# A change to a kernel

A Trainium2 kernel in Tile. Each change is traced through the code before it is run; then its result is given, and at the end why.

## The inputs

The reference program's inputs, by name, type and shape:

~~~text
L0_attn_x: float32 [4, 512, 128]
L0_attn_W_dq: float32 [64, 128]
L0_attn_W_uq: float32 [128, 64]
L0_attn_W_dkv: float32 [64, 128]
L0_attn_W_uk: float32 [128, 64]
L0_attn_W_uv: float32 [128, 64]
L0_attn_W_o: float32 [128, 128]
L0_ffn_router_w: float32 [128, 8]
L0_ffn_w0_kernel: float32 [8, 128, 688]
L0_ffn_w1_kernel: float32 [8, 128, 688]
L0_ffn_wo_kernel: float32 [8, 688, 128]
L1_attn_Wq: float32 [128, 128]
L1_attn_Wk: float32 [128, 128]
L1_attn_Wv: float32 [128, 128]
L1_attn_Wo: float32 [128, 128]
L1_attn_bo: float32 [128]
L1_ffn_Wr1: float32 [128, 32]
L1_ffn_br1: float32 [32]
L1_ffn_Wr2: float32 [32, 8]
L1_ffn_br2: float32 [8]
L1_ffn_Ws1: float32 [128, 512]
L1_ffn_bs1: float32 [512]
L1_ffn_Ws2: float32 [512, 128]
L1_ffn_bs2: float32 [128]
L1_ffn_We1: float32 [8, 128, 512]
L1_ffn_be1: float32 [8, 512]
L1_ffn_We2: float32 [8, 512, 128]
L1_ffn_be2: float32 [8, 128]
~~~

## The kernel

This version passes the check below. Parts that the changes do not touch are left out, as marked.

~~~python
import math
from types import SimpleNamespace
from contextlib import ExitStack
import concourse.bass as bass
import concourse.tile as tile
from concourse import mybir
from concourse.masks import make_identity
from concourse._compat import with_exitstack
F32 = mybir.dt.float32
F32R = mybir.dt.float32r
BF16 = mybir.dt.bfloat16
U32 = mybir.dt.uint32
I32 = mybir.dt.int32
AF = mybir.ActivationFunctionType
ALU = mybir.AluOpType
AX = mybir.AxisListType
P = 128
B, T, C = 4, 512, 128
NQ = T // P
NH, HD = 16, 8
NBLK = 4
SCALE = 1.0 / math.sqrt(HD)
EPS = 1e-5
NE = 8
BIG = 1e30
MASKED = -(2.0**100)
WHOLE = 1.5 * 2.0**23
NG = 4
CAP = 64
SLOTS = NG * CAP
H = 688
NHC = 6
TAIL = H - 5 * P
LAG = 2
I = 512
NIC = I // P
LOW = C // 4
NT = 2 * NQ
NBK = 2 * NT + NE - 1
ORDER = "mmmmmmmaaaaaaaaaa"
HT = 5
def bc(ap, axis, shape):
    return ap.unsqueeze(axis).to_broadcast(shape)
def merge(*streams):
    live = []
    for n, (gen, marks) in enumerate(streams):
        live.append([marks[0][0], n, 0, gen, marks])
    while live:
        it = min(live, key=lambda x: x[:2])
        _, n, k, gen, marks = it
        try:
            next(gen)
        except StopIteration:
            live.remove(it)
            continue
        k += 1
        if k == marks[-1][1] and len(marks[-1]) > 2:
            live.remove(it)
            continue
        for (t0, k0, *_), (t1, k1, *_) in zip(marks, marks[1:]):
            if k <= k1 or (t1, k1) == marks[-1][0:2]:
                it[0] = t0 + (t1 - t0) * (k - k0) / (k1 - k0)
                break
        it[2] = k
@with_exitstack
def macaron_kernel(
    ctx: ExitStack,
    tc: tile.TileContext,
    x_in,
# ... lines 70 to 97 left out
):
    nc = tc.nc
    const = ctx.enter_context(tc.tile_pool(name="const", bufs=1))
    ln = ctx.enter_context(tc.tile_pool(name="ln", bufs=2))
    dram = ctx.enter_context(tc.tile_pool(name="dram", bufs=1, space=bass.MemoryType.DRAM))
    pl = SimpleNamespace()
    def open_pool(stack, name, side="left", psum=False, bufs=1):
        with tc.using_default_side(side):
            kw = {"space": bass.MemoryType.PSUM} if psum else {}
            pool = stack.enter_context(tc.tile_pool(name=name, bufs=bufs, reuse_waits="tile", **kw))
        setattr(pl, name, pool)
    def big_tile(name):
        return pl.big.tile([P, 2, 512], F32, tag="big", name=name)
    def acc_tile(name):
        return pl.acc.tile([P, 512], F32, tag="acc", name=name)
    def raw(ap):
        return ap.bitcast(F32)
# ... lines 115 to 117 left out
    for b in range(B):
        xb = const.tile([P, NQ, C], F32, tag=f"x{b}", name=f"x{b}")
        nc.sync.dma_start(out=xb, in_=x_v[b])
        xs.append(xb)
    rw = const.tile([P, NE], F32, tag="rw", name="rw")
    nc.scalar.dma_start(out=rw, in_=router_w)
    ident = const.tile([P, P], F32, tag="ident", name="ident")
    make_identity(nc, ident)
    ident_h = const.tile([P, P], BF16, tag="ident_h", name="ident_h")
    nc.vector.tensor_copy(ident_h, ident)
    ones_h = const.tile([P, P], BF16, tag="ones_h", name="ones_h")
    nc.vector.memset(ones_h, 1.0)
    upper_h = const.tile([P, P], BF16, tag="upper_h", name="upper_h")
    neg_h = const.tile([P, P], BF16, tag="neg_h", name="neg_h")
    with tc.tile_pool(name="masks", bufs=1) as mp:
        m = mp.tile([P, P], F32, tag="m", name="m_upper")
        nc.gpsimd.memset(m, 1.0)
        nc.gpsimd.affine_select(
            out=m, in_=m, pattern=[[1, P]], compare_op=ALU.is_gt, fill=0.0, base=0, channel_multiplier=-1
        )
        nc.vector.tensor_copy(upper_h, m)
        m = mp.tile([P, P], F32, tag="m2", name="m_neg")
        nc.gpsimd.memset(m, 0.0)
        nc.gpsimd.affine_select(
            out=m, in_=m, pattern=[[-1, P]], compare_op=ALU.is_ge, fill=MASKED, base=0, channel_multiplier=1
        )
        nc.vector.tensor_copy(neg_h, m)
    iota_c = const.tile([P, CAP], F32, tag="iota_c", name="iota_c")
    nc.gpsimd.iota(
        iota_c, pattern=[[1, CAP]], base=0, channel_multiplier=0, allow_small_or_imprecise_dtypes=True
    )
    iota_m = const.tile([P, NE], F32, tag="iota_m", name="iota_m")
    nc.gpsimd.iota(
        iota_m, pattern=[[1, NE]], base=-NE, channel_multiplier=0, allow_small_or_imprecise_dtypes=True
    )
    base_r = const.tile([P, 2 * NG, NE], F32, tag="base_r", name="base_r")
# ... lines 154 to 160 left out
    mhalf = const.tile([P, NQ], F32, tag="mhalf", name="mhalf")
    nc.gpsimd.memset(mhalf, -0.5)
    def load(ap, rows, cols, name):
        t = const.tile([rows, cols], F32, tag=name, name=name)
        nc.scalar.dma_start(out=t, in_=ap)
        return t
    wr1 = load(Wr1, C, LOW, "wr1")
    br1_t = load(br1.rearrange("(p o) -> p o", o=1), LOW, 1, "br1")
    wr2 = const.tile([LOW + 1, NE], F32, tag="wr2", name="wr2")
    nc.scalar.dma_start(out=wr2[0:LOW, :], in_=Wr2)
    nc.scalar.dma_start(out=wr2[LOW : LOW + 1, :], in_=br2.rearrange("(o e) -> o e", o=1))
    b1 = const.tile([P, NE + 1, NIC], F32, tag="b1", name="b1")
    wqk0 = [const.tile([P, 2, C], F32R, tag=f"wqk0_{k}", name=f"wqk0_{k}") for k in range(2)]
    wv0 = const.tile([P, C], F32, tag="wv0", name="wv0")
    wqkv1 = const.tile([P, 3, C], F32, tag="wqkv1", name="wqkv1")
    wo1 = const.tile([P, C], F32, tag="wo1", name="wo1")
    def layernorm(b, name, pool=None):
        st = ln.tile([P, NQ, 6], F32, tag="st", name=f"st_{name}")
        mv = ln.tile([P, NQ, 2], F32, tag="mv", name=f"mv_{name}")
        for t in range(NQ):
            nc.vector.bn_stats(st[:, t, :], xs[b][:, t, :])
            nc.vector.bn_aggr(mv[:, t, :], st[:, t, :])
        var = ln.tile([P, NQ], F32, tag="var", name=f"var_{name}")
        nc.vector.tensor_scalar(var, mv[:, :, 1], EPS, None, ALU.add)
        rstd = ln.tile([P, NQ], F32, tag="rstd", name=f"rstd_{name}")
        nc.gpsimd.tensor_tensor(rstd, var, mhalf, ALU.pow)
        xn = (pool or ln).tile([P, NQ, C], F32, tag="xn", name=f"xn_{name}")
        for t in range(NQ):
            nc.vector.tensor_scalar(
                xn[:, t, :], xs[b][:, t, :], mv[:, t, 0:1], rstd[:, t : t + 1], ALU.subtract, ALU.mult
            )
        return xn
    def transpose_batch(src, name, ps=None):
        ps = acc_tile(f"pst_{name}") if ps is None else ps
        for t in range(NQ):
            nc.tensor.transpose(ps[:, t * P : (t + 1) * P], src[:, t, :], ident)
        return ps
    def split(dst_hi, dst_lo, src, hi_engine="act", lo_engine="dve"):
        if hi_engine == "act":
            nc.scalar.copy(dst_hi, src)
        else:
            nc.vector.tensor_copy(dst_hi, src)
        eng = nc.vector if lo_engine == "dve" else nc.gpsimd
        eng.tensor_tensor(dst_lo, src, raw(dst_hi), ALU.subtract)
    def product3(ps, w_hi, w_lo, x_hi, x_lo, start=True, stop=True):
        nc.tensor.matmul(ps, lhsT=w_hi, rhs=x_hi, start=start, stop=False)
        nc.tensor.matmul(ps, lhsT=w_hi, rhs=x_lo, start=False, stop=False)
        nc.tensor.matmul(ps, lhsT=w_lo, rhs=x_hi, start=False, stop=stop)
    def top2(lg, n, m1, m2, pool, name, again):
        shape = [P, n, NE]
        places = bc(iota_m, 1, shape)
        def tmp(tag, last=NE):
            return pool.tile([P, n, last], F32, tag=tag, name=f"{tag}_{name}")
# ... lines 214 to 240 left out
    def halves(h):
        return (2 * h, 2 * h + 1)
    def layer0():
        def wide(name, dt=F32R):
            return pl.u8.tile([P, 4 * T], dt, tag="u8", name=name)
        def row(name, dt=F32):
            return pl.u2.tile([P, T], dt, tag="u2", name=name)
        def arow(name, dt=F32):
            return pl.ua.tile([P, T], dt, tag="ua", name=name)
        def load_w(e, name):
            r = pl.wr.tile([P, 11 * P], F32, tag="wr", name=f"wr_{name}_{e}")
            tail = r[:, 10 * P : 11 * P].rearrange("p (u c) -> p u c", u=2)
            nc.gpsimd.memset(tail[:, :, TAIL:64], 0.0)
            for u, w in enumerate((w0_kernel, w1_kernel)):
                nc.sync.dma_start(out=r[:, 5 * u * P : 5 * (u + 1) * P], in_=w[e][:, 0 : 5 * P])
                nc.sync.dma_start(out=tail[:, u, 0:TAIL], in_=w[e][:, 5 * P : H])
            w = pl.ws.tile([P, 2, 11, P], F32R, tag="ws", name=f"ws_{name}_{e}")
            dst = w.rearrange("p s k c -> p s (k c)")
            split(dst[:, 0, :], dst[:, 1, :], r)
            return w
        zero = const.tile([P, NH], F32, tag="zero", name="zero")
        nc.vector.memset(zero, 0.0)
        def small_weights():
            def loaded(ap, rows, cols, name):
                t = row(name)[0:rows, 0:cols]
                nc.scalar.dma_start(out=t, in_=ap)
                return t
            def transposed(t, rows, cols, name):
                ps = acc_tile(f"ps_{name}")
                nc.tensor.transpose(ps[0:cols, 0:rows], t, ident[0:rows, 0:rows])
                return ps[0:cols, 0:rows]
            def product(lhsT, rhs, m, n, name, keep=True):
                ps = acc_tile(f"ps_{name}")
                nc.tensor.matmul(ps[0:m, 0:n], lhsT=lhsT, rhs=rhs, start=True, stop=True)
                return kept(ps[0:m, 0:n], m, n, name) if keep else ps[0:m, 0:n]
            def kept(ps, m, n, name):
                t = row(name)[0:m, 0:n]
                nc.vector.tensor_copy(t, ps)
                return t
            R = 64
# ... lines 281 to 313 left out
        def f0_prep(r, h, st):
            name = f"f0_{r}{h}"
            n = 2 * NG
            lg = pl.rt.tile([P, 2, NG, NE], F32, tag="lg", name=f"lg_{name}")
# ... lines 318 to 339 left out
            m12 = pl.rt.tile([P, 2, NG, 2, NE], BF16, tag="m12", name=f"m12_{name}")
# ... lines 341 to 344 left out
            W = NG * 2 * NE
# ... lines 346 to 354 left out
            def tmp(tag):
                return pl.rt.tile([P, n, NE], F32, tag=tag, name=f"{tag}_{name}")
# ... lines 357 to 359 left out
            first_n = pl.rt.tile([P, NG, NE], F32, tag="first_n", name=f"first_n_{name}")
# ... lines 361 to 401 left out
            idx = pl.rt.tile([P, n, 2], U32, tag="idx", bufs=2, name=f"idx_{name}")
            gate = pl.rt.tile([P, n, 2], F32, tag="gate", bufs=2, name=f"gate_{name}")
            rowf = pl.rt.tile([P, n, 2], F32, tag="rowf", name=f"rowf_{name}")
# ... lines 405 to 413 left out
        def f0_main(r, h, st):
            name = f"f0_{r}{h}"
            eo_d = dram.tile([NE * SLOTS, C], F32, tag=f"eo{r}{h}", name=f"eo_{name}")
            st["eo"] = eo_d
            def hidden(e, m, w):
                x_hi, x_lo = (st["xe"][e // 4][:, s, e % 4, :] for s in range(2))
                hT = row(f"hT_{name}_{e}_{m}").rearrange("p (k c) -> p k c", k=2)
                ps = big_tile(f"ps_h_{name}_{e}_{m}").rearrange("p u (k c) -> p u k c", k=2)
                parts = [(u, k, 5 * u + 2 * m + k) for u in range(2) for k in range(2) if 2 * m + k < 5]
                if m == 2:
                    parts.append((0, 1, 10))
                for u, k, at in parts:
                    product3(ps[:, u, k, :], w[:, 0, at, :], w[:, 1, at, :], x_hi, x_lo)
                gl = row(f"gl_{name}_{e}_{m}").rearrange("p (k c) -> p k c", k=2)
                nc.scalar.activation(gl, ps[:, 0], AF.Gelu_apprx_tanh)
                if m < 2:
                    nc.vector.tensor_tensor(hT, gl, ps[:, 1], ALU.mult)
                else:
                    nc.vector.tensor_tensor(hT[:, 0, :], gl[:, 0, :], ps[:, 1, 0, :], ALU.mult)
                    nc.vector.tensor_tensor(
                        hT[0:TAIL, 1, :], gl[0:TAIL, 1, :], ps[64 : 64 + TAIL, 0, 1, :], ALU.mult
                    )
                return hT
            def load_wo(e):
                wo = pl.fw.tile([P, NHC, C], F32, tag="wo", name=f"wo_{name}_{e}")
                full = (NHC - 1) * P
                nc.sync.dma_start(
                    out=wo[:, 0 : NHC - 1, :], in_=wo_kernel[e, 0:full, :].rearrange("(k p) c -> p k c", p=P)
                )
                nc.sync.dma_start(out=wo[0:TAIL, NHC - 1, :], in_=wo_kernel[e, full:H, :])
                return wo
            def outputs(e, m, hT, wo, ps):
                for s in range(2):
                    for k in range(2 * m, 2 * m + 2):
                        K = P if k < NHC - 1 else TAIL
                        nc.tensor.matmul(
                            ps[:, s * C : (s + 1) * C],
                            lhsT=hT[0:K, k % 2, s * P : (s + 1) * P],
                            rhs=wo[0:K, k, :],
                            start=(s == 0 and k == 0),
                            stop=(s == 1 and k == NHC - 1),
                        )
                if m == 2:
                    eo = pl.fw.tile([P, 2, C], F32, tag="eo", name=f"eo_{name}_{e}")
                    nc.scalar.copy(eo.rearrange("p s c -> p (s c)"), ps[:, 0 : 2 * C])
                    nc.sync.dma_start(
                        out=eo_d[e * SLOTS : (e + 1) * SLOTS, :].rearrange("(s p) c -> p s c", p=P), in_=eo
                    )
            waiting = []
            ws_of = {}
            for e in range(NE):
# ... lines 465 to 468 left out
                for m in range(3):
# ... lines 470 to 472 left out
                    if m == 0 and e + 1 < NE:
                        ws_of[e + 1] = load_w(e + 1, name)
                    if len(waiting) > LAG:
                        outputs(*waiting.pop(0))
                    yield
            for it in waiting:
                outputs(*it)
                yield
        def f0_tail(r, h, st):
            name = f"f0_{r}{h}"
            for t in range(2 * NQ):
                i = (t % 2) * NG + t // 2
                y = pl.fw.tile([P, 2, C], F32, tag="y2", bufs=2, name=f"y2_{name}_{t}")
# ... lines 486 to 499 left out
        stacks = [
            [dram.tile([NH * 32, T], F32, tag=f"stack{k}{u}", name=f"stack{k}{u}") for u in range(2)]
            for k in range(2)
        ]
        for k in range(2):
# ... lines 505 to 507 left out
            else:
                one = const.tile([P, 1], F32, tag="row1", name="row1")
# ... lines 510 to 519 left out
        for k in range(2):
            va = pl.attc.tile([P, NQ, NH * 9 + 24], F32, tag=f"va{k}", name=f"va{k}")
# ... lines 522 to 524 left out
        mp = pl.attc.tile([P, NQ, 4, 32], F32R, tag="mpad", name="mpad")
# ... lines 526 to 558 left out
        def att_load(b, blk, st):
            both = []
            for k in range(2):
                t = arow(f"s{k}_{b}_{blk}", F32R)
                nc.gpsimd.dma_start(out=t, in_=stacks[k][b % 2][blk * P : (blk + 1) * P, :])
                both.append(t)
            st[blk] = both
        def quadrant(i):
            return slice(32 * i, 32 * i + 32)
        def maxima(b, blk, st):
            q, k = st[blk]
            name = f"m_{b}_{blk}"
            mneg = pl.att.tile([P, NQ, 4], F32, tag="mneg", name=f"mneg_{name}")
# ... lines 572 to 604 left out
        def attend(b, blk, st):
# ... lines 606 to 610 left out
            def scores(kcs, pair):
# ... lines 612 to 625 left out
                es = pl.att.tile([P, 2, T], F32, tag="es", bufs=4, name=f"es_{name}_{kcs[0]}_{pair}")
# ... lines 627 to 639 left out
            def values(kcs, es):
                for kc in kcs:
                    q0 = kc * P
                    for i in range(4):
                        at = 9 * (4 * blk + i)
                        nc.tensor.matmul(
                            po[quadrant(i), q0:T],
                            lhsT=va[:, kc, at : at + 32],
                            rhs=es[i // 2][:, i % 2, at_of[kc] : at_of[kc] + T - q0],
                            start=(kc == 0),
                            stop=(kc == NQ - 1),
                        )
# ... lines 652 to 669 left out
            rec = pl.att.tile([P, NQ, 4, 1], F32, tag="rec", name=f"rec_{name}")
            nc.vector.reciprocal(rec, pv[:, :, :, 0:1])
            y = pl.att.tile([P, NQ, 32], F32, tag="y", name=f"y_{name}")
# ... lines 673 to 709 left out
    def layer1():
        WB = I + NIC
        def bank(tag, name):
            pool, tag, bufs = psum_of[tag]
            return getattr(pl, pool).tile([P, 512], F32, tag=tag, bufs=bufs, name=name)
        def iota(shape, pattern, base, mult, tag):
            t = pl.p1.tile(shape, F32, tag=tag, name=tag)
            nc.gpsimd.iota(
                t, pattern=pattern, base=base, channel_multiplier=mult, allow_small_or_imprecise_dtypes=True
            )
            return t
# ... lines 721 to 724 left out
        tiles = iota([P, NT, 2], [[1, NT], [0, 2]], 0, 0, "tiles")
        which = iota([P, NT, 2], [[0, NT], [1, 2]], 1, 0, "which")
        spare_p = iota([P, NBK], [[P, NBK]], (NT - NBK) * P, 1, "spare_p")
        below = pl.p1.tile([P, NE, NE], F32, tag="below", name="below")
# ... lines 729 to 739 left out
        def l1_setup():
            w1_d = dram.tile([NE, P, WB], F32, tag="w1_d", name="w1_d")
# ... lines 742 to 745 left out
            w2 = pl.m1c.tile([P, NE + 1, NIC, C], F32, tag="w2", name="w2")
            wsh = pl.m1c.tile([P, 2, I], F32R, tag="wsh", name="wsh")
            wsr = pl.u2.tile([P, I], F32, tag="u2", name="wsr")
# ... lines 749 to 753 left out
            b2 = pl.m1c.tile([NE + 1, C], F32, tag="b2", name="b2")
            bsr = pl.m1c.tile([NE + 1, C], F32, tag="bsr", name="bsr")
# ... lines 756 to 760 left out
            b2p = pl.m1c.tile([3, NE + 1, C], BF16, tag="b2p", name="b2p")
            for k in range(3):
                bh = pl.m1c.tile([NE + 1, C], BF16, tag=f"bh{k}", name=f"bh{k}")
# ... lines 764 to 769 left out
        def f1_prep(n, h, st):
            name = f"f1_{n}{h}"
            lg = pl.p1.tile([P, NT, NE], F32, tag="lg", name=f"lg_{name}")
            xn_d = dram.tile([NT * P, C], F32, tag=f"xn{n}{h}", name=f"xn_{name}")
            st["xnT"] = []
            for i, b in enumerate(halves(h)):
# ... lines 776 to 781 left out
                xnT = pl.p1.tile([P, T], F32, tag="xnT", bufs=4, name=f"xnT_{name}_{i}")
# ... lines 783 to 786 left out
                rT = pl.p1.tile([LOW + 1, T], F32, tag="rT", name=f"rT_{name}_{i}")
                nc.gpsimd.memset(rT[LOW : LOW + 1, :], 1.0)
                nc.scalar.activation(rT[0:LOW, :], ps[0:LOW, :], AF.Relu, bias=br1_t)
                ps = bank("r", f"ps_r2_{name}_{i}")
# ... lines 791 to 802 left out
            m12 = pl.p1.tile([P, NT, 2, NE], BF16, tag="m12", name=f"m12_{name}")
            m1, m2 = m12[:, :, 0, :], m12[:, :, 1, :]
            prob = top2(lg, NT, m1, m2, pl.p1, name, again=False)
            yield
            W = NT * 2 * NE
# ... lines 808 to 824 left out
            total = pl.p1.tile([P, NE, 1], F32, tag="total", name=f"total_{name}")
# ... lines 826 to 828 left out
            sq = pl.p1.tile([P, NE, NE], F32, tag="sq", name=f"sq_{name}")
# ... lines 830 to 832 left out
            nblk = pl.p1.tile([P, NE], F32, tag="nblk", name=f"nblk_{name}")
            nc.vector.tensor_reduce(nblk.unsqueeze(2), sq, AX.X, ALU.add)
            nc.vector.tensor_tensor(sq, below, bc(nblk, 1, [P, NE, NE]), ALU.mult)
            ahead = pl.p1.tile([P, NE], F32, tag="ahead", name=f"ahead_{name}")
            nc.vector.tensor_reduce(ahead.unsqueeze(2), sq, AX.X, ALU.add)
            of = pl.p1.tile([1, NBK, NE], BF16, tag="of", name=f"of_{name}")
            nc.vector.tensor_tensor(
                of, bc(step_p[0:1, :], 2, [1, NBK, NE]), bc(ahead[0:1, :], 1, [1, NBK, NE]), ALU.is_ge
            )
            be = pl.p1.tile([1, NBK, 1], F32, tag="be", name=f"be_{name}")
            nc.vector.tensor_reduce(be, of, AX.X, ALU.add)
            bei = pl.p1.tile([1, NBK], I32, tag="bei", bufs=2, name=f"bei_{name}")
            nc.vector.tensor_scalar(bei.unsqueeze(2), be, 1.0, None, ALU.subtract)
            st["be"] = bei
            yield
            pos = pl.p1.tile([P, NT * 2, NE], F32, tag="pos", name=f"pos_{name}")
# ... lines 849 to 855 left out
            rowf = pl.p1.tile([P, NT * 2, 1], F32, tag="rowf", name=f"rowf_{name}")
            nc.vector.tensor_reduce(rowf, pos, AX.X, ALU.add)
            blk = pl.p1.tile([P, NT * 2, 1], F32, tag="blk", name=f"blk_{name}")
            nc.vector.tensor_scalar(blk, rowf, 0.5 - P / 2, 1.0 / P, ALU.add, ALU.mult)
            nc.vector.tensor_scalar(blk, blk, WHOLE, None, ALU.add)
            nc.vector.tensor_scalar(blk, blk, WHOLE, None, ALU.subtract)
            place = pl.p1.tile([P, NT * 2, 1], F32, tag="place", name=f"place_{name}")
            nc.vector.scalar_tensor_tensor(place, blk, -float(P), rowf, ALU.mult, ALU.add)
            yield
            shape = [P, NT * 2, NBK]
            a = pl.p1.tile(shape, BF16, tag="a", name=f"a_{name}")
            nc.vector.tensor_tensor(a, blk.to_broadcast(shape), bc(iota_b, 1, shape), ALU.is_equal)
            a2 = pl.p1.tile([P, NT * 2, 3, NBK], BF16, tag="a2", name=f"a2_{name}")
            nc.vector.tensor_scalar(a2[:, :, 0, :], a, part, None, ALU.mult)
            for u, what in enumerate((tiles, which)):
                nc.vector.tensor_tensor(
                    a2[:, :, 1 + u, :], a, what.rearrange("p t s -> p (t s)").unsqueeze(2).to_broadcast(shape), ALU.mult
                )
            r = pl.p1.tile([P, NT * 2, P], BF16, tag="r", name=f"r_{name}")
            shape = [P, NT, P]
            for k in range(2):
                nc.vector.tensor_tensor(
                    r[:, k * NT : (k + 1) * NT, :],
                    bc(iota_p, 1, shape),
                    place[:, k * NT : (k + 1) * NT, :].to_broadcast(shape),
                    ALU.is_equal,
                )
                yield
            pt = bank("r", f"pt_{name}")
            for g in range(NT * 2):
                nc.tensor.matmul(
                    pt[:, 0 : 3 * NBK],
                    lhsT=r[:, g, :],
                    rhs=a2[:, g].rearrange("p u b -> p (u b)"),
# ... lines 890 to 892 left out
            tokf = pl.p1.tile([P, 3, NBK], F32, tag="tokf", name=f"tokf_{name}")
            nc.vector.tensor_copy(tokf, pt[:, 0 : 3 * NBK].rearrange("p (u b) -> p u b", u=3))
            toki = pl.p1.tile([P, NBK], U32, tag="toki", bufs=2, name=f"toki_{name}")
            nc.vector.scalar_tensor_tensor(toki, tokf[:, 1, :], float(P), tokf[:, 0, :], ALU.mult, ALU.add)
            to = pl.p1.tile([P, NBK], U32, tag="to", bufs=2, name=f"to_{name}")
            spare, which_f = (pl.p1.tile([P, NBK], F32, tag=f"to{k}", name=f"to{k}_{name}") for k in range(2))
            nc.vector.scalar_tensor_tensor(spare, tokf[:, 2, :], 0.0, spare_p, ALU.is_equal, ALU.mult)
            nc.vector.scalar_tensor_tensor(which_f, tokf[:, 2, :], float(NT * P), toki, ALU.mult, ALU.add)
            nc.vector.scalar_tensor_tensor(to, which_f, float((NBK - NT) * P), spare, ALU.add, ALU.add)
            st["to"] = to
            st["tok"] = toki
            st["xn"] = xn_d
            yield
            shape = [P, NT, NE]
            d = pl.p1.tile(shape, F32, tag="d", name=f"d_{name}")
            nc.vector.tensor_tensor(d, m2, m1, ALU.subtract)
            nc.vector.tensor_tensor(d, d, prob, ALU.mult)
            gate = pl.p1.tile([P, NT, 2], F32, tag="gate", bufs=2, name=f"gate_{name}")
            g1, g2 = gate[:, :, 0:1], gate[:, :, 1:2]
            nc.vector.tensor_reduce(g2, d, AX.X, ALU.add)
            nc.scalar.activation(g2, g2, AF.Exp, scale=0.5)
            nc.vector.tensor_scalar(g1, g2, 1.0, None, ALU.add)
            nc.vector.reciprocal(g1, g1)
            nc.vector.tensor_tensor(g2, g2, g1, ALU.mult)
            nc.vector.tensor_scalar(gate, gate, 0.5, None, ALU.mult)
            st["gate"] = gate
            yield
        def f1_shared(n, b, xnT):
            x2 = [pl.m1.tile([P, T], F32R, tag=f"x2{s}", bufs=1, name=f"x2{s}_{n}_{b}") for s in range(2)]
            split(*x2, xnT)
            hT = []
            for k in range(NIC):
# ... lines 925 to 927 left out
                hT.append(pl.m1.tile([P, T], F32, tag="hT", bufs=HT, name=f"hTs_{n}_{b}_{k}"))
# ... lines 929 to 945 left out
        def f1_main(n, h, st):
            name = f"f1_{n}{h}"
            y_d = dram.tile([(NBK + 2 * NT) * P, C], F32, tag=f"y{n}{h}", name=f"y_{name}")
            st["y"] = y_d
            FOUR = 4
            def gather(q):
                xe = pl.m1.tile([P, FOUR, C], F32, tag="xe", name=f"xe_{name}_{q}")
                m = min(FOUR, NBK - q * FOUR)
                for j in range(m):
                    k = q * FOUR + j
                    nc.gpsimd.indirect_dma_start(
                        out=xe[:, j, :],
                        out_offset=None,
                        in_=st["xn"],
                        in_offset=bass.IndirectOffsetOnAxis(ap=st["tok"][:, k : k + 1], axis=0),
                    )
                ps = bank("x", f"ps_xe_{name}_{q}")
                for j in range(m):
                    nc.tensor.transpose(ps[:, j * P : (j + 1) * P], xe[:, j, :], ident)
                xeT = pl.m1.tile([P, FOUR, P], F32, tag="xeT", name=f"xeT_{name}_{q}")
                nc.scalar.copy(
                    xeT[:, 0:m, :], ps[:, 0 : m * P].rearrange("p (j c) -> p j c", c=P)
                )
                return xeT
            def hidden(k, xeT):
                ps = bank("h", f"ps_h_{name}_{k}")
                wb = pl.m1.tile([P, WB], F32, tag="wb", bufs=4, name=f"wb_{name}_{k}")
                e = nc.sync.value_load(st["be"][0:1, k : k + 1], min_val=0, max_val=NE - 1)
                nc.sync.dma_start(out=wb, in_=w.w1_d[bass.ds(e, 1)].rearrange("a p c -> (a p) c"))
                for c in range(NIC):
                    nc.tensor.matmul(
                        ps[:, c * P : (c + 1) * P],
                        lhsT=wb[:, c * P : (c + 1) * P],
                        rhs=xeT[:, k % FOUR, :],
                        start=True,
                        stop=True,
                    )
                hT = pl.m1.tile([P, T], F32, tag="hT", bufs=HT, name=f"hT_{name}_{k}").rearrange(
                    "p (c s) -> p c s", c=NIC
                )
                for c in range(NIC):
                    nc.scalar.activation(
                        hT[:, c, :], ps[:, c * P : (c + 1) * P], AF.Silu, bias=wb[:, I + c : I + c + 1]
                    )
                return hT
            def outputs(k, hT):
                q, j = divmod(k, FOUR)
                m = min(FOUR, NBK - q * FOUR)
                if j == 0:
                    st["po"] = bank("y", f"ps_y_{name}_{q}")
                ps = st["po"]
                e = nc.tensor.value_load(st["be"][0:1, k : k + 1], min_val=0, max_val=NE - 1)
                for c in range(NIC):
                    nc.tensor.matmul(
                        ps[:, j * C : (j + 1) * C],
                        lhsT=hT[:, c, :],
                        rhs=w.w2[:, bass.ds(e, 1), c, :].rearrange("p a c -> p (a c)"),
                        start=(c == 0),
                        stop=False,
                    )
                nc.tensor.matmul(
                    ps[:, j * C : (j + 1) * C],
                    lhsT=ones_h[0:3, :],
                    rhs=w.b2p[:, bass.ds(e, 1), :].rearrange("p a c -> p (a c)"),
                    start=False,
                    stop=True,
                )
                if j == m - 1:
                    y = pl.m1.tile([P, FOUR, C], F32, tag="y", name=f"y_{name}_{q}")
                    nc.scalar.copy(y[:, 0:m, :], ps[:, 0 : m * C].rearrange("p (j c) -> p j c", c=C))
                    for i in range(m):
                        put = nc.gpsimd.indirect_dma_start(
                            out=y_d,
                            out_offset=bass.IndirectOffsetOnAxis(ap=st["to"][:, k - j + i : k - j + i + 1], axis=0),
                            in_=y[:, i, :],
                            in_offset=None,
                        )
                        tc.declare_no_dep(put.ins, group=f"y_{name}", reason="rows of their own")
                        tc.add_to_no_dep_group(f"y_{name}", put.ins)
            waiting = []
            xeT = gather(0)
            for k in range(NBK):
                if k % FOUR == 0:
                    now = xeT
                    if k + FOUR < NBK:
                        xeT = gather(k // FOUR + 1)
                waiting.append((k, hidden(k, now)))
                if len(waiting) > LAG:
                    outputs(*waiting.pop(0))
                yield
            for it in waiting:
                outputs(*it)
            yield
        def f1_tail(n, b, st):
            y = pl.m1.tile([P, 2, NQ, C], F32, tag="y2", bufs=2, name=f"y2_{n}{b}")
            y_v = st["y"][NBK * P :, :].rearrange("(s t p) c -> s p t c", s=2, p=P)
            for s in range(2):
                nc.sync.dma_start(out=y[:, s], in_=y_v[s][:, NQ * (b % 2) : NQ * (b % 2) + NQ, :])
            for t in range(NQ):
                xt = xs[b][:, t, :]
                for s in range(2):
                    nc.vector.scalar_tensor_tensor(
                        xt, y[:, s, t, :], st["gate"][:, NQ * (b % 2) + t, s : s + 1], xt, ALU.mult, ALU.add
                    )
                yield
            if n == 1:
                nc.sync.dma_start(out=out_v[b], in_=xs[b])
        NR = T // 16
        diags = SimpleNamespace()
        def att_consts():
            diags.k = pl.a1.tile([P, NR, 16 * NH], F32, tag="kd", name="kd")
            diags.q = pl.a1.tile([P, 2, NR // 2, 2 * NH], F32, tag="qd", name="qd")
            diags.v = pl.a1.tile([P, 8 * HD, 2 * NR], F32, tag="vd", name="vd")
            nc.gpsimd.memset(diags.q, 0.0)
            nc.gpsimd.memset(diags.k, 0.0)
            nc.gpsimd.memset(diags.v, 0.0)
        def attention(b):
            xn = layernorm(b, f"a1_{b}", pl.a1)
            ps = bank("a", f"pst_a1_{b}")
            for t in range(NQ):
                nc.tensor.transpose(ps[:, t * P : (t + 1) * P], xn[:, t, :], ident)
            xnT = pl.a1.tile([P, T], F32, tag="xnTa", name=f"xnT_a1_{b}")
            nc.scalar.copy(xnT, ps)
            yield
            q_d, k_d = (dram.tile([T, C], F32, tag=f"{k}{b}", name=f"{k}_d{b}") for k in "qk")
            v_d = dram.tile([C, T], F32, tag=f"v{b}", name=f"v_d{b}")
            qk = pl.a1.tile([P, 2, NQ, C], F32, tag="qk", name=f"qk_{b}")
            for m in range(2):
                ps = bank("a", f"ps_qk_{b}_{m}")
                for t in range(2):
                    at = (2 * m + t) * P
                    nc.tensor.matmul(
                        ps[:, t * 2 * C : (t + 1) * 2 * C],
                        lhsT=xnT[:, at : at + P],
                        rhs=wqkv1[:, 0:2, :].rearrange("p k c -> p (k c)"),
                        start=True,
# ... lines 1082 to 1084 left out
            for k, d in enumerate((q_d, k_d)):
                nc.sync.dma_start(out=d.rearrange("(t p) c -> p t c", p=P), in_=qk[:, k])
            ps = bank("a", f"ps_v1_{b}")
            nc.tensor.matmul(ps, lhsT=wqkv1[:, 2, :], rhs=xnT, start=True, stop=True)
            vT = pl.a1.tile([P, T], F32, tag="vT", name=f"vT_{b}")
            nc.scalar.copy(
                vT.rearrange("p (c r m) -> p c r m", r=NR, m=2), ps.rearrange("p (r m c) -> p c r m", r=NR, m=2)
            )
            nc.sync.dma_start(out=v_d, in_=vT)
            yield
            for c in range(16):
                nc.sync.dma_start(
                    out=diags.k[8 * c : 8 * c + 8, :, NH * c : NH * (c + 1)],
                    in_=k_d.rearrange("(r c) (d h) -> c d r h", c=16, d=HD)[c],
                )
            for u in range(2):
                nc.sync.dma_start(
                    out=diags.q[:, u, :, NH * u : NH * (u + 1)],
                    in_=q_d.rearrange("(u r c) (d h) -> u c d r h", u=2, c=16, d=HD)[u].rearrange(
                        "c d r h -> (c d) r h"
                    ),
                )
            yield
            es = []
            for m in range(2):
                ps = bank("a", f"ps_s1_{b}_{m}")
                for j in range(2):
                    for u in range(2):
                        for i in range(4):
                            r = 4 * (2 * m + j) + i
                            nc.tensor.matmul(
                                ps[32 * i : 32 * i + 32, j * 256 : (j + 1) * 256],
                                lhsT=diags.q[:, u, r, :],
                                rhs=diags.k[:, u * NR // 2 + r, :],
                                start=(u == 0),
                                stop=(u == 1),
                            )
                shape = [P, T // NH, NH]
                mx = pl.a1.tile([P, T // NH, 1], F32, tag="mx1", bufs=2, name=f"mx1_{b}_{m}")
                psn = ps.rearrange("p (g k) -> p g k", k=NH)
                nc.vector.tensor_reduce(mx, psn, AX.X, ALU.max)
                e = pl.a1.tile(shape, F32, tag="e", bufs=3, name=f"e_{b}_{m}")
                nc.vector.tensor_tensor(e, psn, mx.to_broadcast(shape), ALU.subtract)
                nc.scalar.activation(e, e, AF.Exp, scale=SCALE)
                sm = pl.a1.tile([P, T // NH, 1], F32, tag="sm1", bufs=2, name=f"sm1_{b}_{m}")
                nc.vector.tensor_reduce(sm, e, AX.X, ALU.add)
                nc.vector.reciprocal(sm, sm)
                nc.vector.tensor_tensor(e, e, sm.to_broadcast(shape), ALU.mult)
                es.append(e.rearrange("p g k -> p (g k)"))
                yield
            for c in range(8):
                nc.sync.dma_start(
                    out=diags.v[NH * c : NH * (c + 1), HD * c : HD * (c + 1), :],
                    in_=v_d.rearrange("(h d) (c x) -> c h d x", d=HD, c=8)[c],
                )
            yT = pl.a1.tile([P, T], F32, tag="yT", name=f"yT_{b}")
            for m, e in enumerate(es):
                ps = bank("a", f"ps_eT_{b}_{m}")
                for i in range(4):
                    nc.tensor.transpose(ps[:, i * P : (i + 1) * P], e[:, i * P : (i + 1) * P], ident)
                eT = pl.a1.tile([P, T], F32, tag="eT", bufs=2, name=f"eT_{b}_{m}")
                nc.scalar.copy(eT, ps)
                ps = bank("a", f"ps_o1_{b}_{m}")
                pso = ps.rearrange("p (j u m x) -> p j m u x", j=2, u=2, m=2)
                vd = diags.v.rearrange("p x (u r m) -> p m r u x", u=2, m=2)
                for j in range(2):
                    for half in range(2):
                        for i in range(4):
                            at = (2 * j + half) * P + 32 * i
                            nc.tensor.matmul(
                                pso[32 * i : 32 * i + 32, j, half],
                                lhsT=eT[:, at : at + 32],
                                rhs=vd[:, half, 4 * (2 * m + j) + i],
                                start=True,
                                stop=True,
                            )
                o = pl.a1.tile([P, T], F32, tag="o", bufs=2, name=f"o_{b}_{m}")
                nc.scalar.copy(o, ps)
                yield
                ps = bank("a", f"ps_oT_{b}_{m}")
                for i in range(4):
                    nc.tensor.transpose(ps[:, i * P : (i + 1) * P], o[:, i * P : (i + 1) * P], ident)
                to = yT.rearrange("p (h u j i) -> p u j i h", u=2, j=4, i=4)
                of = ps.rearrange("p (j w i u h) -> p w u j i h", j=2, w=2, i=4, u=2)
                for u in range(2):
# ... lines 1170 to 1172 left out
            for t in range(NQ):
                at = slice(t * C, (t + 1) * C)
                nc.tensor.matmul(ps[:, at], lhsT=yT[:, at], rhs=wo1, start=True, stop=False)
                nc.tensor.matmul(ps[:, at], lhsT=ones_h[0:3, :], rhs=w.b2p[:, NE, :], start=False, stop=True)
            nc.vector.tensor_tensor(xs[b], xs[b], ps.rearrange("p (t c) -> p t c", c=C), ALU.add)
            yield
        return SimpleNamespace(
            prep=f1_prep,
            main=f1_main,
            shared=f1_shared,
            tail=f1_tail,
            attention=attention,
            att_consts=att_consts,
            setup=l1_setup,
        )
    def span(gen, *marks):
        return gen, marks
    def run(*gens):
        for g in gens:
            for _ in g:
                pass
    right = ExitStack()
    open_pool(right, "p1", side="right")
    open_pool(right, "m1c", side="right")
    ps_left, ps_right = ExitStack(), ExitStack()
    open_pool(ps_left, "big", psum=True, bufs=3)
    open_pool(ps_right, "acc", side="right", psum=True, bufs=2)
    psum_of["r"] = "acc", "acc", 2
    ffn0, att0 = ExitStack(), ExitStack()
    for name, bufs in (("wr", 1), ("ws", 2), ("fw", 2), ("rt", 1), ("u8", 4), ("u2", 11)):
        open_pool(ffn0, name, bufs=bufs)
    for name, bufs in (("ua", 9), ("att", 2), ("attc", 1)):
        open_pool(att0, name, bufs=bufs)
    l0 = layer0()
    fst = {(r, h): {} for r in range(4) for h in range(2)}
    def prep(r, h):
        yield from (l0.prep if r < 2 else l1.prep)(r % 2, h, fst[r, h])
    def main(r, h):
        yield from (l0.main if r < 2 else l1.main)(r % 2, h, fst[r, h])
    def tail(r, h):
        yield from l0.tail(r, h, fst[r, h])
    def tail1(n, b):
        yield from l1.tail(n, b, fst[2 + n, b // 2])
    def shared(n, b):
        yield from l1.shared(n, b, fst[2 + n, b // 2]["xnT"][b % 2])
    run(prep(0, 0))
    l1 = layer1()
    def attention(h):
        first, second = (l1.attention(b) for b in halves(h))
        for gen, steps in ((first, 3), (second, 2), (first, 2), (second, 1), (first, None), (second, None)):
            while steps is None or steps > 0:
                if next(gen, 0) == 0:
                    break
                steps = None if steps is None else steps - 1
                yield
    merge(
        span(main(0, 0), (0, 0), (56, 26)),
        span(prep(0, 1), (4, 0), (40, 12)),
        span(l0.small_weights(), (6, 0), (30, 8)),
        span(main(0, 1), (56, 0), (90, 14), (165, 26)),
        span(tail(0, 0), (56.5, 0), (64, 4)),
        span(l0.att_prep(0, l0.ast[0]), (65, 0), (78, 5)),
        span(l0.att_prep(1, l0.ast[1]), (80, 0), (100, 5)),
        span(l0.att_main((0, 1)), (85, 0), (165, 140)),
        span(l1.setup(), (100, 0), (101, 1)),
        span(tail(0, 1), (166, 0), (174, 4)),
        span(prep(1, 0), (168, 0), (185, 12)),
        span(l0.att_prep(2, l0.ast[2]), (180, 0), (190, 5)),
        span(l0.att_prep(3, l0.ast[3]), (195, 0), (220, 5)),
        span(main(1, 0), (185, 0), (245, 26)),
        span(l0.att_main((2, 3)), (200, 0), (280, 140)),
        span(tail(1, 0), (246, 0), (250, 4)),
        span(prep(2, 0), (251, 0), (268, 10)),
    )
    att0.close()
# ... lines 1248 to 1250 left out
    psum_of.update(h=("hy", "h", 1), y=("hy", "y", 1), x=("acc", "acc", 2))
    open_pool(right, "m1", side="right")
    l1a0 = main(2, 0)
    merge(
        span(prep(1, 1), (0, 0), (20, 12)),
        span(l1a0, (0, 0), (25, 12, "pause")),
        span(main(1, 1), (22, 0), (75, 26)),
        span(tail(1, 1), (77, 0), (85, 4)),
    )
    ffn0.close()
    ps_left.close()
    open_pool(ps_left, "late", psum=True)
    psum_of.update(h=("late", "h", 2), y=("late", "y", 2), a=("hy", "h", 1), x=("hy", "y", 1))
    att1 = ExitStack()
    open_pool(att1, "a1")
    l1.att_consts()
    run(l1a0, shared(0, 0), shared(0, 1))
    run(prep(2, 1), tail1(0, 0), tail1(0, 1), attention(0))
    run(shared(0, 2), shared(0, 3), main(2, 1), tail1(0, 2), tail1(0, 3), prep(3, 0), attention(1))
    run(prep(3, 1), shared(1, 0), shared(1, 1), main(3, 0), tail1(1, 0), tail1(1, 1))
    run(main(3, 1), shared(1, 2), shared(1, 3), tail1(1, 2), tail1(1, 3))
    for stack in (att1, right, ps_left, ps_right):
        stack.close()
_INS = [
# ... lines 1275 to 1280 left out
_OUTS = [((B, T, C), "float32")]
def kernel(**inputs):
    import numpy as _np
    import concourse.bacc as _bacc
    import concourse.tile as _tile
    from concourse import mybir as _mybir
    from concourse.bass_utils import run_bass_kernel_spmd as _run
    nc = _bacc.Bacc("TRN2", target_bir_lowering=False, num_devices=1)
    arrays, args = {}, []
    for name in _INS:
        a = _np.ascontiguousarray(inputs[name])
        arrays[f"in_{name}_dram"] = a
        args.append(nc.dram_tensor(f"in_{name}_dram", a.shape, _mybir.dt.from_np(a.dtype), kind="ExternalInput").ap())
    for i, (shape, dtype) in enumerate(_OUTS):
        dt = _mybir.dt.from_np(_np.dtype(dtype))
        args.append(nc.dram_tensor(f"out_{i}_dram", shape, dt, kind="ExternalOutput").ap())
    with _tile.TileContext(nc, schedule_with_timeline_sim=True) as tc:
        macaron_kernel(tc, *args)
    r = _run(nc, [arrays], core_ids=[0])
    got = tuple(r.results[0][f"out_{i}_dram"] for i in range(len(_OUTS)))
    return got[0]
~~~

## The check

Each version is built for the chip and then run in the instruction-level simulator with its race detector on. The run must end, and the outputs must be finite and agree with the reference within bounds. A version can fail by a data race, a semaphore race, a deadlock, NaN or inf, wrong values, a read of memory that it has not written, or a refusal by the build. The simulator fills memory that was never written with NaN and refuses most reads of bytes that still belong to an earlier tile. Tile gives a tile its slot at its first write; tiles of one tag take their slots in the order in which the code first writes them, while other ready work may be reordered; a deadlock over slots is found when the kernel is built.

## Change 1, to the kernel above

~~~diff
--- before.py
+++ after.py
@@ -1,6 +1,6 @@
 import math
 from types import SimpleNamespace
-from contextlib import ExitStack
+from contextlib import ExitStack, nullcontext
 import concourse.bass as bass
 import concourse.tile as tile
 from concourse import mybir
@@ -39,6 +39,7 @@
 NBK = 2 * NT + NE - 1
 ORDER = "mmmmmmmaaaaaaaaaa"
 HT = 5
+NWB = 4
 def bc(ap, axis, shape):
     return ap.unsqueeze(axis).to_broadcast(shape)
 def merge(*streams):
@@ -883,7 +884,7 @@
                 yield
             pt = bank("r", f"pt_{name}")
             for g in range(NT * 2):
-                nc.tensor.matmul(
+                st["routed"] = nc.tensor.matmul(
                     pt[:, 0 : 3 * NBK],
                     lhsT=r[:, g, :],
                     rhs=a2[:, g].rearrange("p u b -> p (u b)"),
@@ -967,11 +968,15 @@
                     xeT[:, 0:m, :], ps[:, 0 : m * P].rearrange("p (j c) -> p j c", c=P)
                 )
                 return xeT
+            wbs = {}
+            def load_w(k):
+                if k < NBK:
+                    wbs[k] = pl.m1.tile([P, WB], F32, tag="wb", bufs=NWB, name=f"wb_{name}_{k}")
+                    e = nc.sync.value_load(st["be"][0:1, k : k + 1], min_val=0, max_val=NE - 1)
+                    nc.sync.dma_start(out=wbs[k], in_=w.w1_d[bass.ds(e, 1)].rearrange("a p c -> (a p) c"))
             def hidden(k, xeT):
                 ps = bank("h", f"ps_h_{name}_{k}")
-                wb = pl.m1.tile([P, WB], F32, tag="wb", bufs=4, name=f"wb_{name}_{k}")
-                e = nc.sync.value_load(st["be"][0:1, k : k + 1], min_val=0, max_val=NE - 1)
-                nc.sync.dma_start(out=wb, in_=w.w1_d[bass.ds(e, 1)].rearrange("a p c -> (a p) c"))
+                wb = wbs.pop(k)
                 for c in range(NIC):
                     nc.tensor.matmul(
                         ps[:, c * P : (c + 1) * P],
@@ -987,6 +992,7 @@
                     nc.scalar.activation(
                         hT[:, c, :], ps[:, c * P : (c + 1) * P], AF.Silu, bias=wb[:, I + c : I + c + 1]
                     )
+                load_w(k + NWB)
                 return hT
             def outputs(k, hT):
                 q, j = divmod(k, FOUR)
@@ -1023,7 +1029,10 @@
                         tc.declare_no_dep(put.ins, group=f"y_{name}", reason="rows of their own")
                         tc.add_to_no_dep_group(f"y_{name}", put.ins)
             waiting = []
+            for k in range(NWB):
+                load_w(k)
             xeT = gather(0)
+            yield
             for k in range(NBK):
                 if k % FOUR == 0:
                     now = xeT
@@ -1037,7 +1046,7 @@
                 outputs(*it)
             yield
         def f1_tail(n, b, st):
-            y = pl.m1.tile([P, 2, NQ, C], F32, tag="y2", bufs=2, name=f"y2_{n}{b}")
+            y = pl.m1.tile([P, 2, NQ, C], F32, tag="y2", name=f"y2_{n}{b}")
             y_v = st["y"][NBK * P :, :].rearrange("(s t p) c -> s p t c", s=2, p=P)
             for s in range(2):
                 nc.sync.dma_start(out=y[:, s], in_=y_v[s][:, NQ * (b % 2) : NQ * (b % 2) + NQ, :])
@@ -1053,12 +1062,13 @@
         NR = T // 16
         diags = SimpleNamespace()
         def att_consts():
-            diags.k = pl.a1.tile([P, NR, 16 * NH], F32, tag="kd", name="kd")
-            diags.q = pl.a1.tile([P, 2, NR // 2, 2 * NH], F32, tag="qd", name="qd")
+            diags.k = [pl.a1.tile([P, NR, 16 * NH], F32, tag=f"kd{u}", name=f"kd{u}") for u in range(2)]
+            diags.q = [pl.a1.tile([P, 2, NR // 2, 2 * NH], F32, tag=f"qd{u}", name=f"qd{u}") for u in range(2)]
             diags.v = pl.a1.tile([P, 8 * HD, 2 * NR], F32, tag="vd", name="vd")
-            nc.gpsimd.memset(diags.q, 0.0)
-            nc.gpsimd.memset(diags.k, 0.0)
-            nc.gpsimd.memset(diags.v, 0.0)
+            for d in (diags.k[0], diags.q[0], diags.v, diags.k[1], diags.q[1]):
+                flat = d.rearrange("p a b c -> p (a b c)") if len(d.shape) == 4 else d.rearrange("p a b -> p (a b)")
+                for at in range(0, flat.shape[1], 1024):
+                    nc.vector.memset(flat[:, at : at + 1024], 0.0)
         def attention(b):
             xn = layernorm(b, f"a1_{b}", pl.a1)
             ps = bank("a", f"pst_a1_{b}")
@@ -1086,7 +1096,7 @@
                 nc.sync.dma_start(out=d.rearrange("(t p) c -> p t c", p=P), in_=qk[:, k])
             ps = bank("a", f"ps_v1_{b}")
             nc.tensor.matmul(ps, lhsT=wqkv1[:, 2, :], rhs=xnT, start=True, stop=True)
-            vT = pl.a1.tile([P, T], F32, tag="vT", name=f"vT_{b}")
+            vT = pl.a1.tile([P, T], F32, tag="o", name=f"vT_{b}")
             nc.scalar.copy(
                 vT.rearrange("p (c r m) -> p c r m", r=NR, m=2), ps.rearrange("p (r m c) -> p c r m", r=NR, m=2)
             )
@@ -1094,15 +1104,21 @@
             yield
             for c in range(16):
                 nc.sync.dma_start(
-                    out=diags.k[8 * c : 8 * c + 8, :, NH * c : NH * (c + 1)],
+                    out=diags.k[b % 2][8 * c : 8 * c + 8, :, NH * c : NH * (c + 1)],
                     in_=k_d.rearrange("(r c) (d h) -> c d r h", c=16, d=HD)[c],
                 )
             for u in range(2):
                 nc.sync.dma_start(
-                    out=diags.q[:, u, :, NH * u : NH * (u + 1)],
+                    out=diags.q[b % 2][:, u, :, NH * u : NH * (u + 1)],
                     in_=q_d.rearrange("(u r c) (d h) -> u c d r h", u=2, c=16, d=HD)[u].rearrange(
                         "c d r h -> (c d) r h"
                     ),
+                )
+            yield
+            for c in range(8):
+                nc.sync.dma_start(
+                    out=diags.v[NH * c : NH * (c + 1), HD * c : HD * (c + 1), :],
+                    in_=v_d.rearrange("(h d) (c x) -> c h d x", d=HD, c=8)[c],
                 )
             yield
             es = []
@@ -1114,8 +1130,8 @@
                             r = 4 * (2 * m + j) + i
                             nc.tensor.matmul(
                                 ps[32 * i : 32 * i + 32, j * 256 : (j + 1) * 256],
-                                lhsT=diags.q[:, u, r, :],
-                                rhs=diags.k[:, u * NR // 2 + r, :],
+                                lhsT=diags.q[b % 2][:, u, r, :],
+                                rhs=diags.k[b % 2][:, u * NR // 2 + r, :],
                                 start=(u == 0),
                                 stop=(u == 1),
                             )
@@ -1123,7 +1139,7 @@
                 mx = pl.a1.tile([P, T // NH, 1], F32, tag="mx1", bufs=2, name=f"mx1_{b}_{m}")
                 psn = ps.rearrange("p (g k) -> p g k", k=NH)
                 nc.vector.tensor_reduce(mx, psn, AX.X, ALU.max)
-                e = pl.a1.tile(shape, F32, tag="e", bufs=3, name=f"e_{b}_{m}")
+                e = pl.a1.tile(shape, F32, tag="e", bufs=2, name=f"e_{b}_{m}")
                 nc.vector.tensor_tensor(e, psn, mx.to_broadcast(shape), ALU.subtract)
                 nc.scalar.activation(e, e, AF.Exp, scale=SCALE)
                 sm = pl.a1.tile([P, T // NH, 1], F32, tag="sm1", bufs=2, name=f"sm1_{b}_{m}")
@@ -1132,12 +1148,7 @@
                 nc.vector.tensor_tensor(e, e, sm.to_broadcast(shape), ALU.mult)
                 es.append(e.rearrange("p g k -> p (g k)"))
                 yield
-            for c in range(8):
-                nc.sync.dma_start(
-                    out=diags.v[NH * c : NH * (c + 1), HD * c : HD * (c + 1), :],
-                    in_=v_d.rearrange("(h d) (c x) -> c h d x", d=HD, c=8)[c],
-                )
-            yT = pl.a1.tile([P, T], F32, tag="yT", name=f"yT_{b}")
+            yT = pl.a1.tile([P, T], F32, tag="xnTa", name=f"yT_{b}")
             for m, e in enumerate(es):
                 ps = bank("a", f"ps_eT_{b}_{m}")
                 for i in range(4):
@@ -1158,7 +1169,7 @@
                                 start=True,
                                 stop=True,
                             )
-                o = pl.a1.tile([P, T], F32, tag="o", bufs=2, name=f"o_{b}_{m}")
+                o = pl.a1.tile([P, T], F32, tag="o", name=f"o_{b}_{m}")
                 nc.scalar.copy(o, ps)
                 yield
                 ps = bank("a", f"ps_oT_{b}_{m}")
@@ -1217,12 +1228,13 @@
         yield from l1.shared(n, b, fst[2 + n, b // 2]["xnT"][b % 2])
     run(prep(0, 0))
     l1 = layer1()
-    def attention(h):
+    def attention(h, st):
         first, second = (l1.attention(b) for b in halves(h))
-        for gen, steps in ((first, 3), (second, 2), (first, 2), (second, 1), (first, None), (second, None)):
+        for gen, steps in ((first, 4), (second, 3), (first, None), (second, None)):
             while steps is None or steps > 0:
-                if next(gen, 0) == 0:
-                    break
+                with tc.issue_after(st["routed"].ins) if steps is None else nullcontext():
+                    if next(gen, 0) == 0:
+                        break
                 steps = None if steps is None else steps - 1
                 yield
     merge(
@@ -1253,7 +1265,7 @@
     l1a0 = main(2, 0)
     merge(
         span(prep(1, 1), (0, 0), (20, 12)),
-        span(l1a0, (0, 0), (25, 12, "pause")),
+        span(l1a0, (0, 0), (25, 13, "pause")),
         span(main(1, 1), (22, 0), (75, 26)),
         span(tail(1, 1), (77, 0), (85, 4)),
     )
@@ -1263,12 +1275,22 @@
     psum_of.update(h=("late", "h", 2), y=("late", "y", 2), a=("hy", "h", 1), x=("hy", "y", 1))
     att1 = ExitStack()
     open_pool(att1, "a1")
+    run(l1a0, shared(0, 0), shared(0, 1))
+    run(prep(2, 1))
+    l1b0 = main(2, 1)
+    next(l1b0)
+    run(tail1(0, 0), tail1(0, 1))
     l1.att_consts()
-    run(l1a0, shared(0, 0), shared(0, 1))
-    run(prep(2, 1), tail1(0, 0), tail1(0, 1), attention(0))
-    run(shared(0, 2), shared(0, 3), main(2, 1), tail1(0, 2), tail1(0, 3), prep(3, 0), attention(1))
-    run(prep(3, 1), shared(1, 0), shared(1, 1), main(3, 0), tail1(1, 0), tail1(1, 1))
-    run(main(3, 1), shared(1, 2), shared(1, 3), tail1(1, 2), tail1(1, 3))
+    run(attention(0, fst[2, 1]))
+    run(shared(0, 2), shared(0, 3), l1b0, tail1(0, 2), tail1(0, 3), prep(3, 0))
+    l1a1 = main(3, 0)
+    next(l1a1)
+    run(attention(1, fst[3, 0]))
+    run(prep(3, 1))
+    l1b1 = main(3, 1)
+    next(l1b1)
+    run(shared(1, 0), shared(1, 1), l1a1, tail1(1, 0), tail1(1, 1))
+    run(shared(1, 2), shared(1, 3), l1b1, tail1(1, 2), tail1(1, 3))
     for stack in (att1, right, ps_left, ps_right):
         stack.close()
 _INS = [
~~~

### Trace

1. Hunks in order.
- Import of `nullcontext`; `NWB = 4`.
- `st["routed"]` keeps the last `pt` matmul of `f1_prep`.
- New `load_w(k)`: tag `wb` of pool `m1`, bufs 4, loaded ahead; `hidden` pops `wbs[k]` and ends with `load_w(k + NWB)`.
- `f1_main` opens with `load_w(0..3)`, `gather(0)` and a new `yield`.
- `y2` drops `bufs=2`; `m1` is opened with default bufs 1.
- `diags.k`, `diags.q` doubled (`kd0/1`, `qd0/1`); memsets go to VectorE in 1024-column pieces.
- `vT` moves to tag `o`; k and q loads index `b % 2`.
- The `diags.v` loads move ahead of the scores, with their own `yield`.
- `e` bufs 3 to 2; `yT` moves to tag `xnTa`; `o` bufs 2 to 1.
- Driver `attention(h, st)`: steps (first 4, second 3, first rest, second rest), `issue_after` on the rest.
- Pause mark 12 to 13; final schedule pre-starts `l1b0`, `l1a1`, `l1b1` with `next`.

2. `load_w` alone. `NBK = 2*8 + 8 - 1 = 23`. Tiles wb0..3 take the four slots. `hidden(0)` reads wb0 in four matmuls and four Silu activations, then `load_w(4)` needs wb0's slot, released by those reads. Middle: `hidden(10)` loads wb14. `hidden(18)` loads wb22; `hidden(19..22)` are stopped by `if k < NBK`. Within one main the rotation closes. The pause mark gains one for the one added `yield`, so `l1a0` still stops after 12 trips.

3. `l1b0`. `run(l1a0, ...)` finishes main(2,0), so all its `wb` and `xeT` tiles have readers already written. `prep(2,1)` writes `st["be"]`, `st["tok"]`, `st["xn"]` before `next(l1b0)`. It takes four `wb` slots, one `xe`, one `xeT`. Between it and the rest of `l1b0` lie `tail1`, `attention(0)`, `shared`; the printed lines of these use tags `y2`, `x2*`, `hT` and pool `a1`, none of `wb`, `xe`, `xeT`. Lines 925 to 927 and 929 to 945 of `f1_shared` are left out. The PSUM tile of `gather` is released by the `nc.scalar.copy` in the same call. No slot cycle here.

4. `l1a1` then `l1b1`. The order of the code:
`l1a1 = main(3, 0); next(l1a1)` writes wb_f1_10_0..3, filling all four `wb` slots, and xeT_f1_10_0, filling the single `xeT` slot (`tag="xeT"`, no bufs, pool default 1 from `open_pool(right, "m1", side="right")`).
Then `run(attention(1, ...))`, `run(prep(3, 1))`, then `l1b1 = main(3, 1); next(l1b1)` writes wb_f1_11_0..3 and xeT_f1_11_0.
Only afterwards does `run(shared(1, 0), shared(1, 1), l1a1, ...)` continue main(3,0), and `l1b1` continues in the last `run`.
So the write order of tag `wb` is A0 A1 A2 A3, B0 B1 B2 B3, A4 ... A22, B4 ... (A = main(3,0), B = main(3,1)).

5. Can that order be served by four slots? Tiles of one tag are first written in code order. B0 needs a slot, freed when `hidden(0)` of A has read A0. Grant that `hidden(0..3)` of A run: B0..B3 then hold all four slots. A4 comes next and needs a slot; the holders B0..B3 are released only by `hidden(0..3)` of B. `hidden(0)` of B needs an `h` bank from `bank("h", ...)` with bufs 2 and an `hT` tile of tag `hT`, `bufs=HT`. Those tiles are written in code after the `h` and `hT` tiles of A's `hidden(4..22)`, so by the tag-order rule B's first `h` tile is first written after A's `hidden(4)` tile. A's `hidden(4)` matmul reads `lhsT=wb[:, ...]` of A4. Cycle: A4 waits on release of B0, which waits on B's `hidden(0)`, which waits on A's `hidden(4)`, which waits on A4. The cycle holds on every schedule.

6. Same question for `xeT`. Order: A-xeT0, B-xeT0, A-xeT1 (from `gather(1)` at k = 0 of A). In the passing code `gather(1)` precedes `hidden(0)` with one slot: xeT1 waits for `hidden(0..3)`, which are other ready work and can be moved ahead, since they need no later tile of that tag. Now B-xeT0 takes the slot after A's `hidden(3)` and keeps it until B's `hidden(3)`; A-xeT1, read by A's `hidden(4)` as `rhs=xeT[:, k % FOUR, :]`, cannot be written before that. A second cycle through the `h` order, independent of the first. `xe` is released by the transposes inside `gather` and adds nothing.

7. `diags.v`, one tile for both batches. Yields of `attention(b)`: 1 after `xnT`, 2 after the `v_d` store, 3 after k/q loads, 4 after v loads. `first` takes 4 steps and loads v; `second` takes 3 and stops before its v load; `first` then runs to the end and reads `vd`; then `second` loads v. Does `next(gen, 0) == 0` end early? A bare `yield` gives None, not 0, so counts hold. The second batch's write follows the first's reads in code order, and Tile tracks the tile. Values are right.

8. `diags.k[b % 2]`, `diags.q[b % 2]`: `halves(h)` gives b = 2h, 2h+1, so the two interleaved batches use different tiles. Memset widths: k is 32 × 256 = 8192, q is 2 × 16 × 32 = 1024, v is 64 × 64 = 4096, all multiples of 1024; every column is zeroed, and `att_consts()` precedes `attention(0, ...)`. fp32 SBUF memset on VectorE is a legal operand.

9. Shared tags in `a1`. `xnTa`: xnT(first), xnT(second), yT(first), yT(second); both xnT are last read by the v matmul before yield 2, and yT(first) is last read by the final `wo1` matmuls before `second` resumes. `o`: vT(first), vT(second), each released by its DMA to `v_d`, then o tiles, each released by the `ps_oT` transposes before the next. `e` bufs 2: `first` holds two until its `eT` transposes; `second` starts its scores later. Lines 1170 to 1172 are left out. These rotations are acyclic.

10. `y2` with one slot: each tile is read by its own `scalar_tensor_tensor` loop before the next `tail1` begins, so it only serialises. `issue_after(st["routed"].ins)` points to a matmul of `prep(2,1)` or `prep(3,0)`, both traced before the attention that uses them, and `fst[r, h]["routed"]` is set by then; the edge points backwards.

11. Space. Growth per partition: `kd1` 32768 B, `qd1` 4096 B. Savings: `y2` 4096, `e` 2048, `vT` 2048, `yT` 2048, `o` 2048, in all 12288 B. Net +24576 B. Pool `p1` has tiles in left-out lines, so the total cannot be formed; the trimmed buffers suggest a tight fit, and a refusal for space stays possible.

12. Weighing. The slot cycles of steps 5 and 6 follow from printed lines and hold on every schedule; they are found while the kernel is scheduled at build. A space refusal is only possible and unproven. Steps 7 to 10 give no race or stale read. The forecast is a deadlock over the `wb` and `xeT` slots, caused by `next(l1b1)` ahead of the rest of `l1a1`.

Verdict before the run: it deadlocks (chance of passing: 7 in 100).

### Result

The version deadlocked.

~~~text
DeadlockException: Deadlock detected!
Tile x20_1_3_11299 (needed by I-11301, InstTensorCopy from kernel.py::201) is waiting for a slot of tag 'x20' of pool 'm1' (bufs=1); all of that tag's slots are held by x20_1_2_11253.
Tile wb_f1_10_4_10315 (needed by I-10325, InstDMACopy from kernel.py::976) is waiting for a slot of tag 'wb' of pool 'm1' (bufs=4); all of that tag's slots are held by wb_f1_11_0_10129, wb_f1_11_1_10140, wb_f1_11_2_10151, wb_f1_11_3_10162.
Tile xeT_f1_10_1_10303 (needed by I-10304, InstTensorCopy from kernel.py::967) is waiting for a slot of tag 'xeT' of pool 'm1' (bufs=1); all of that tag's slots are held by xeT_f1_11_0_10191.
Tile ps_xe_f1_10_2_10431 (needed by I-10432, InstMatmult from kernel.py::965) is waiting for a slot of tag 'y' of pool 'hy' (bufs=1); all of that tag's slots are held by ps_xe_f1_10_1_10298.
Tile xe_f1_10_3_10593 (needed by I-10596, InstDMACopy from kernel.py::957) is waiting for a slot of tag 'xe' of pool 'm1' (bufs=1); all of that tag's slots are held by xe_f1_10_2_10418.
If the tiles on a line above must be live at the same time, raise bufs= for their tag or give some of them another tag.
  line 1319, in kernel: with _tile.TileContext(nc, schedule_with_timeline_sim=True) as tc:
~~~

## Trying a fix

Steps 4 to 6 found this: `wb_f1_10_4` waits behind `wb_f1_11_0` to `wb_f1_11_3` (bufs=4), and `xeT_f1_10_1` behind `xeT_f1_11_0` (bufs=1). The first tiles of `l1b1` must follow the last of `l1a1`; moving `next(l1b1)` costs no space. The other early starts follow finished mains.

~~~diff
--- before.py
+++ after.py
@@ -1288,7 +1288,8 @@
     run(attention(1, fst[3, 0]))
     run(prep(3, 1))
+    run(shared(1, 0), shared(1, 1), l1a1)
     l1b1 = main(3, 1)
     next(l1b1)
-    run(shared(1, 0), shared(1, 1), l1a1, tail1(1, 0), tail1(1, 1))
+    run(tail1(1, 0), tail1(1, 1))
     run(shared(1, 2), shared(1, 3), l1b1, tail1(1, 2), tail1(1, 3))
     for stack in (att1, right, ps_left, ps_right):
~~~

Tag `wb` is now written as all 23 tiles of main(3,0), then those of main(3,1), and `xeT` likewise, so every holder has its readers ahead of the next main's tiles. The start of `l1b1` still precedes two tails, as with `l1b0`. No tile grows. The two `be`, `tok` and `to` slots suffice for preps (3,0) and (3,1). What remains is a fault the deadlock hid, such as a slip in left-out lines; it weighs little. Chance of passing: 85 in 100.

The patched version passed the check.

The run confirms that the build now orders every slot and that outputs pass in the simulator; the patched version was not run on a chip. The patch cures the fault. It gives up the start of `l1b1` ahead of `shared(1, 0)`, `shared(1, 1)` and the rest of `l1a1`, but keeps it ahead of `tail1(1, 0)` and `tail1(1, 1)`.

## Why change 1 failed

The rule comes from the check's description of Tile: a slot is given at first write, and tiles of one tag are first written in code order. A stream that starts early must therefore not hold slots that an earlier stream still needs for tiles it must write before the early tiles' readers can run. Before the change, one `f1_main` stream was traced to its end before the next began.

On a chip. The build stops while the instructions are being ordered, so no program exists and nothing reaches a chip.

The trace in hindsight. Steps 4 to 6 decided it and hold: the patched version has neither of the cycles that steps 5 and 6 derived. Step 11 left space open: the patched version allocates the same tiles and builds, so space was no fault. Its pass also agrees with steps 2, 3 and 7 to 10, on the simulator. Steps 3, 9 and 11 rested partly on left-out lines and said so; the trace did not foresee the `x20` line, which is likely a backlog behind the same cycles.

To carry over. When a change starts a generator early with `next` so that its prologue fills pool slots, list the write order of each tag it touches and check that the slots the prologue leaves free are enough for the tiles of that tag that an earlier stream must still write before the early tiles' readers can run. A prologue that takes every slot of a tag deadlocks when its readers must wait for an earlier stream that still needs a slot of that tag; tracing the earlier stream to its end first avoids this.
